# A change to a kernel

A Trainium2 kernel in raw Bass. Each change is traced through the code before it is run; then its result is given, and at the end why.

## The inputs

From the reference program:

~~~python
kernel_name = 'mk_flamingo_gated_d2_seqx_r4_70f2af'
~~~

The reference program's inputs, by name, type and shape:

~~~text
x: float32 [4, 512, 256]
ctx_1024: float32 [4, 64, 256]
mask_1x1xSxS2_ik0: int32 [1, 1, 512, 64]
g_xattn: float32 [2]
g_ffn: float32 [2]
L0_xattn_Wq: float32 [256, 256]
L0_xattn_Wk: float32 [256, 256]
L0_xattn_Wv: float32 [256, 256]
L0_xattn_Wo: float32 [256, 256]
L0_ffn_Wr: float32 [256, 8]
L0_ffn_br: float32 [8]
L0_ffn_W1: float32 [8, 256, 1024]
L0_ffn_b1: float32 [8, 1024]
L0_ffn_W2: float32 [8, 1024, 512]
L0_ffn_b2: float32 [8, 512]
L0_ffn_W3: float32 [8, 512, 256]
L0_ffn_b3: float32 [8, 256]
L1_xattn_Wq_w: float32 [256, 256]
L1_xattn_Wq_b: float32 [256]
L1_xattn_Wk_w: float32 [256, 256]
L1_xattn_Wk_b: float32 [256]
L1_xattn_Wv_w: float32 [256, 256]
L1_xattn_Wv_b: float32 [256]
L1_xattn_Wo_w: float32 [256, 256]
L1_xattn_Wo_b: float32 [256]
L1_ffn_gate_w: float32 [2, 256]
L1_ffn_w1: float32 [2, 256, 1024]
L1_ffn_b1: float32 [2, 1024]
L1_ffn_w2: float32 [2, 1024, 256]
L1_ffn_b2: float32 [2, 256]
L1_ffn_sw1: float32 [256, 1024]
L1_ffn_sb1: float32 [1024]
L1_ffn_sw2: float32 [1024, 256]
L1_ffn_sb2: float32 [256]
~~~

## The kernel

This version passes the check below. Parts that the changes do not touch are left out, as marked.

~~~python
import numpy as np
from contextlib import ExitStack
import concourse.bass as bass
from concourse import mybir
F32 = mybir.dt.float32
F32R = mybir.dt.float32r
BF16 = mybir.dt.bfloat16
I32 = mybir.dt.int32
ALU = mybir.AluOpType
ACT = mybir.ActivationFunctionType
AX = mybir.AxisListType
B, S, D = 4, 512, 256
# ... lines 13 to 15 left out
P = 128
T = B * S
NT = T // P
# ... lines 19 to 22 left out
E0, F1, F2 = 8, 1024, 512
E1, FH = 2, 1024
M1, M2, MH = F1 // P, F2 // P, FH // P
SLOT = 256
HALVES = SLOT // P
SLOTS0 = T // SLOT + E0 - 1
# ... lines 29 to 34 left out
BITS = 4
HIDDEN_BANKS = (2, 3, 6, 7)
# ... lines 37 to 44 left out
def normalise(nc, pool, mv, half, tmp, rstd, shift, step, count):
    def link(ins):
# ... lines 47 to 49 left out
        pool.wait_ge(step, count)
    link(nc.gpsimd.tensor_scalar(half, mv[:, :, 1], EPS, -0.5, ALU.add, ALU.mult))
    for _ in range(3):
# ... lines 53 to 58 left out
def normalise_on_vector(nc, dve, mv, var, tmp, rstd, shift, step, q):
    count = 7 * q
    def link(ins):
# ... lines 62 to 64 left out
        dve.wait_ge(step, count)
# ... lines 66 to 89 left out
def sigmoid_attention(nc, k, io):
# ... lines 91 to 93 left out
    LAST = len(NORMS) - 1
# ... lines 95 to 97 left out
    with ctx:
        def sb(name, shape, dt=F32):
            return ctx.enter_context(nc.sbuf_tensor(f"a_{name}", shape, dt))
# ... lines 101 to 122 left out
        warm = sb("warm", [P, 1])
# ... lines 124 to 129 left out
        wh_ok, wl_ok, kp_done, kT_ok, odd_ok, kzh_ok, kzl_ok = (
            sem(n) for n in ("wh_ok", "wl_ok", "kp_done", "kT_ok", "odd_ok", "kzh_ok", "kzl_ok"))
# ... lines 132 to 150 left out
        ps = k["ps"]
        block = ctx.enter_context(nc.Block(no_gpsimd_drain=True))
        @block.sync
        def _(sp):
# ... lines 155 to 179 left out
        def _(pool):
# ... lines 181 to 222 left out
            for q in range(1, LAST):
# ... lines 224 to 232 left out
                else:
# ... lines 234 to 237 left out
                    if b == 1:
# ... lines 239 to 242 left out
                        pool.dma_start(ex, k["xs0"][bass.ds(e * T, SLOT), :].rearrange("(t p) d -> p t d", p=P)).then_inc(ex_ld, 16)
# ... lines 244 to 246 left out
            pool.sem_inc(early.rows_out, 1)
            scatter(B - 2)
        @block.scalar
        def _(act):
            def input_hi(b):
                act.wait_ge(t1_done, b + 1)
                nc.scalar.activation(k["xT_hi"][:, b % 2], ps[:, 0:2, :], ACT.Copy).then_inc(th1_ok, 1)
            def q_hi(b):
# ... lines 255 to 257 left out
                nc.scalar.activation(qT_hi[:, b % 2], ps[:, 2:4, :], ACT.Copy).then_inc(qh_ok, 1)
# ... lines 259 to 265 left out
            def output_hi(b, c):
# ... lines 267 to 269 left out
                nc.scalar.activation(oT_hi[:, c], ps[:, 6 + c, :], ACT.Copy).then_inc(oh_ok, 1)
            act.wait_ge(i_ok, 5)
            flat = kz_hi[:].rearrange("p c b r a n -> p (c b r a n)").rearrange("p (a n) -> p a n", n=P)
            nc.scalar.activation(flat, k["ident"][:, None, :].to_broadcast([P, KZ // P, P]), ACT.Copy, scale=0.0).then_inc(kz0, 1)
            act.wait_ge(k["ctx_ld"], 16)
            nc.scalar.activation(ctx_hi[:], ctx_raw[:, :, :, None, :].to_broadcast([P, C, B, 2, KEYS]), ACT.Copy).then_inc(ctxh_ok, 1)
            act.wait_ge(wk_ld, 16)
            def weights_hi(w):
                nc.scalar.activation(w_hi[:, w], w_raw[:, w], ACT.Copy).then_inc(wh_ok, 1)
# ... lines 279 to 295 left out
            nc.scalar.activation(kT[:].rearrange("p c b n -> p c (b n)"), ps[:, 4:6, 0:B * KEYS], ACT.Copy).then_inc(kT_ok, 1)
            act.wait_ge(odd_ok, 1)
            act.wait_ge(kT_ok, 1)
            act.wait_ge(kz0, KZ_FILLS)
            def spread(j):
                for a in range(2):
                    r = slice(2 * HD * j, 2 * HD * (j + 1))
                    nc.scalar.activation(kz_hi[r, :, :, j, a, :].rearrange("p c b n -> p (c b) n"),
                                         kT[r].rearrange("p c b n -> p (c b) n"), ACT.Copy, scale=odd[r, a:a + 1]).then_inc(kzh_ok, 1)
# ... lines 305 to 309 left out
            for s in range(B + 1):
# ... lines 311 to 327 left out
                if s >= 1:
# ... lines 329 to 331 left out
                    nc.scalar.activation(xrT[:], ps[:, 0:2, :], ACT.Copy).then_inc(th2_ok, 1)
                if s < B:
                    output_hi(s, 1)
                if s == B - 1:
                    act.wait_ge(et_done, 1)
                    nc.scalar.activation(early.rows, ps[:, 5, :].rearrange("p (c n) -> p c n", c=C), ACT.Copy).then_inc(et_ok, 1)
# ... lines 338 to 342 left out
        def _(dve):
# ... lines 344 to 400 left out
            def place(b, bank):
# ... lines 402 to 462 left out
            for s in range(B + 1):
# ... lines 464 to 471 left out
                if s >= 2:
                    place(s - 2, 4 if s == B else 0)
# ... lines 474 to 486 left out
        def _(pe):
# ... lines 488 to 600 left out
            pe.wait_ge(kT_ok, 1)
# ... lines 602 to 639 left out
class EarlySlot:
# ... lines 641 to 643 left out
    def __init__(self, nc, k, sb):
# ... lines 645 to 648 left out
        self.nc, self.ps = nc, k["ps"]
        self.w1, self.w2, self.w3 = sb("w1_raw", [P, M1, C, P]), sb("w2_raw", [P, M2, M1, P]), sb("w3_raw", [P, M2, D])
        self.star, self.be = sb("star", [1, 1], I32), sb("star_be", [P, M1 + M2])
# ... lines 652 to 654 left out
        self.rows, self.h2 = k["xn"][:, HALVES:HALVES + C], k["xn"][:, TB:TB + M2]
        self.w1_ld, self.w2_ld, self.w3_ld, self.b_ld = (sem(n) for n in ("ew1_ld", "ew2_ld", "ew3_ld", "eb_ld"))
        self.done, self.gelu_ok, self.y_done, self.y_st = (sem(n) for n in ("eh_done", "eg_ok", "ey_done", "ey_st"))
        self.rows_out = sem("rows_out")
    def load(self, sp, io):
        e = sp.value_load(self.star[0:1, 0:1], min_val=0, max_val=E0 - 1)
        sp.dma_start(self.w1[:], io["W1"][bass.ds(e * P, P)]).then_inc(self.w1_ld, 16)
        sp.dma_start(self.be[:], io["b12"][:, bass.ds(e * (M1 + M2), M1 + M2)]).then_inc(self.b_ld, 16)
        sp.dma_start(self.w2[:], io["W2"][bass.ds(e * P, P)]).then_inc(self.w2_ld, 16)
        sp.dma_start(self.w3[:], io["W3"][bass.ds(e * P, P)]).then_inc(self.w3_ld, 16)
# ... lines 665 to 686 left out
    def third_layer(self, pe, parts):
        pe.wait_ge(self.w3_ld, 16)
        for j in parts:
            pe.wait_ge(self.gelu_ok, M1 + j + 1)
            for t in range(HALVES):
                last = self.nc.tensor.matmul(self.result(t), self.h2[:, j, t * P:(t + 1) * P], self.w3[:, j],
                                             start=j == 0, stop=j == M2 - 1)
                if j == M2 - 1:
                    last.then_inc(self.y_done, 1)
    def gelu(self, act, chunks):
        for m in chunks:
# ... lines 698 to 702 left out
            self.nc.scalar.activation(self.hidden(m), self.bank(m), ACT.Gelu, bias=self.be[:, m:m + 1]).then_inc(self.gelu_ok, 1)
class Head:
    AHEAD = 2
    NORMS = 2 * B
    def __init__(self, nc, k, sb, stack):
        def sem(name):
            return stack.enter_context(nc.semaphore(f"h_{name}"))
# ... lines 710 to 721 left out
    def gather(self, pool, b):
        for t in range(b * TB, (b + 1) * TB):
            pool.indirect_dma_start(out=self.k["xn"][:, t, :], out_offset=None, in_=self.k["ys0"],
                                    in_offset=bass.IndirectOffsetOnAxis(ap=self.k["back0"][:, t:t + 1], axis=0)).then_inc(self.yg_ok[b], 16)
# ... lines 726 to 741 left out
    def norm_chain(self, dve, q):
# ... lines 743 to 746 left out
        nc.vector.tensor_scalar(self.rstd[:, q].bitcast(I32), self.var[:].bitcast(I32), -0.5, float(RSQRT_SEED),
# ... lines 748 to 757 left out
def softmax_attention(nc, k, io):
# ... lines 759 to 768 left out
    with ctx:
        def sb(name, shape, dt=F32):
            return ctx.enter_context(nc.sbuf_tensor(f"s_{name}", shape, dt))
        def sem(name):
            return ctx.enter_context(nc.semaphore(f"s_{name}"))
# ... lines 774 to 782 left out
        mask_i, cap = sb("mask_i", [P, TB, KEYS], I32), sb("cap", [P, TB, KEYS])
# ... lines 784 to 803 left out
        ps = k["ps"]
# ... lines 805 to 809 left out
        def _(sp):
# ... lines 811 to 818 left out
                sp.dma_start(f32(sw1_lo(h)), k["fw"][0, E1, :, h * FH:(h + 1) * FH]).then_inc(f1_ld[h], 16)
            sp.wait_ge(s_done, NT // 2)
            for h in range(2):
                sp.dma_start(f32(sw2_lo(h)), k["fw"][1, E1, :, h * FH:(h + 1) * FH]).then_inc(f2_ld[h], 16)
        @block.gpsimd
        def _(pool):
            nc.gpsimd.memset(bo[:], 0.0).then_inc(bo0, 1)
# ... lines 826 to 832 stand in the diff
            pool.wait_ge(yg_ok[2], 16 * TB)
            head.gather(pool, 3)
            for n in range(NT + 1):
                if n < NT:
                    pool.wait_ge(mx_ok, n + 1)
                    nc.gpsimd.tensor_tensor(sc[:, n % 3], sc[:, n % 3], top[:, n % 2, :, None].to_broadcast([P, HEADS, KEYS]),
# ... lines 839 to 852 left out
        def _(act):
# ... lines 854 to 864 left out
            def transposed_hi(b, done, ok):
                act.wait_ge(done, b + 1)
                nc.scalar.activation(k["xT_hi"][:, :, b * S:(b + 1) * S], ps[:, 0:2, :], ACT.Copy).then_inc(ok, 1)
# ... lines 868 to 882 left out
            def weights_hi(w):
                nc.scalar.activation(w_hi[:, w], w_raw[:, 2 + w], ACT.Copy).then_inc(wh_ok, 1)
# ... lines 885 to 891 left out
            for h in range(2):
                act.wait_ge(f1_ld[h], 16)
                nc.scalar.activation(sw1_hi(h), f32(sw1_lo(h)), ACT.Copy).then_inc(f1h_ok, 1)
            for n in range(TICKS):
# ... lines 896 to 901 left out
                if r == 3 and 0 <= b - 1 < B:
# ... lines 903 to 905 left out
                    nc.scalar.activation(oT_hi[:], ps[:, 2:4, :], ACT.Copy).then_inc(oh_ok, 1)
                if n in ROWS_AT:
                    transposed_hi(ROWS_AT[n], t2_done, th2_ok)
                if 2 <= n < NT + 2:
# ... lines 910 to 913 left out
                    nc.scalar.activation(pT[:, :, i * P:(i + 1) * P], ps[:, 4:6, :].rearrange("p a (j q) -> p (a j) q", q=P),
                                         ACT.Copy).then_inc(pc_ok, 1)
# ... lines 916 to 921 left out
                if n == NT:
                    act.wait_ge(s_done, NT)
                    for h in range(2):
                        act.wait_ge(f2_ld[h], 16)
                        nc.scalar.activation(sw2_hi(h), f32(sw2_lo(h)), ACT.Copy).then_inc(f2h_ok, 1)
# ... lines 927 to 929 left out
        def _(dve):
# ... lines 931 to 1044 left out
        def _(pe):
# ... lines 1046 to 1198 left out
def routing_steps(nc, k, L, sb, sem):
    E = E1 if L else E0
    lg, pos, meta, xs = (k[f"{n}{L}"] for n in ("lg", "pos", "meta", "xs"))
# ... lines 1202 to 1206 left out
    if L:
        spare = k["lg0"][:].rearrange("p t e -> p (t e)").rearrange("p (n e t) -> p n e t", e=E, t=NT)
        tot, inside, upto = (spare[:, i] for i in range(3))
        place = spare[:, 3].rearrange("p e t -> p (e t)").rearrange("p (t e) -> p t e", e=E)
    else:
        tot, inside, upto = (sb(n, [P, E, NT])[:] for n in ("tot", "inside", "upto"))
        place = sb("place", [P, NT, E])[:]
# ... lines 1214 to 1220 left out
    word = sb("word", [P, E])
    posf = top
    chain_s, consts, oh_ok, pre_ok, pos_ok, scat, meta_ok = (
        sem(n) for n in ("r_chain", "consts", "oh_ok", "pre_ok", "pos_ok", "scat", "meta_ok"))
    if L:
        exp_step = sem("exp_step")
    ps = k["ps"]
    def on_pool(pool, meanwhile):
        for e in range(E):
            nc.gpsimd.memset(rank[:, e:e + 1], float(E - e)).then_inc(consts, 1)
        for j in range(T // SLOT):
            nc.gpsimd.memset(step[:, j:j + 1], float(j * SLOT)).then_inc(consts, 1)
        nc.gpsimd.memset(ones[:], 1.0).then_inc(consts, 1)
        nc.gpsimd.memset(ends[:, 0:1], 0.0).then_inc(consts, 1)
        nc.gpsimd.memset(seen[:, 0:1], 0.0).then_inc(consts, 1)
        nc.gpsimd.memset(meta[:], 0).then_inc(consts, 1)
        nc.gpsimd.memset(inside, 1.0).then_inc(consts, 1)
        pool.wait_ge(consts, E + T // SLOT + 5)
        nc.gpsimd.memset(inside[:, :, 0:1], 0.0).then_inc(consts, 1)
        meanwhile()
        pool.wait_ge(pos_ok, 1)
        for t in range(NT):
            pool.indirect_dma_start(out=xs, out_offset=bass.IndirectOffsetOnAxis(ap=pos[:, t:t + 1], axis=0),
# ... lines 1244 to 1249 left out
    def on_dve(dve, between=lambda step: None):
# ... lines 1251 to 1261 left out
        dve.wait_ge(consts, E + T // SLOT + 6)
# ... lines 1263 to 1280 left out
        link(nc.vector.scalar_tensor_tensor(out=word[:], in0=ends[:, 1:E + 1], scalar=float(1 << BITS), in1=ends[:, 0:E],
                                            op0=ALU.mult, op1=ALU.add))
        link(nc.vector.scalar_tensor_tensor(out=word[:], in0=seen[:, 0:E], scalar=float(1 << 2 * BITS), in1=word[:],
                                            op0=ALU.mult, op1=ALU.add))
        nc.vector.tensor_copy(meta[0:1, 0:E], word[0:1, :]).then_inc(meta_ok, 1)
# ... lines 1286 to 1290 left out
        link(nc.vector.tensor_tensor(place, ps[:, 0, 0:NT * E].rearrange("p (t e) -> p t e", e=E),
                                     tot.rearrange("p e t -> p t e"), ALU.add))
        link(nc.vector.tensor_tensor(place, place, oh[:], ALU.mult))
        link(nc.vector.tensor_reduce(posf[:], place, AX.X, ALU.add))
# ... lines 1295 to 1301 left out
def slots_of(nc, eng, meta, e, most):
    word = eng.value_load(meta[0:1, bass.ds(e, 1)], min_val=0, max_val=(((E0 << BITS) + most) << BITS) + most)
    why = "the table is built with these bounds"
    n0 = nc.s_assert_within(eng.snap(word & ((1 << BITS) - 1)), 0, most - 1, skip_runtime_bounds_check_because=why)
    n1 = nc.s_assert_within(eng.snap((word >> BITS) & ((1 << BITS) - 1)), 0, most, skip_runtime_bounds_check_because=why)
    v = nc.s_assert_within(eng.snap(word >> 2 * BITS), 0, E0, skip_runtime_bounds_check_because=why)
    return n0, n1, v
def experts_phase(nc, k, io):
    BL = M1 + M2
    UNIT_BITS = (E0 * T // P).bit_length() - 1
    ctx = ExitStack()
    with ctx:
        def sb(name, shape, dt=F32):
            return ctx.enter_context(nc.sbuf_tensor(f"e_{name}", shape, dt))
# ... lines 1316 to 1322 left out
        w3_hi, w3_lo = (sb(n, [P, M2, D], F32R) for n in ("w3_hi", "w3_lo"))
        w2_hi, w2_lo = (k[n][:].rearrange("p b c n -> p (b c n)").rearrange("p (m j n) -> p m j n", m=M2, j=M1) for n in ("kz_hi", "kz_lo"))
# ... lines 1325 to 1330 left out
        RING = len(HIDDEN_BANKS)
# ... lines 1332 to 1334 left out
        warm = sb("warm", [P, 2])
        be, be_next = sb("be", [P, BL]), sb("be_next", [P, BL])
# ... lines 1337 to 1339 left out
        h32 = sb("h32", [P, RING, SLOT])
        h_hi, h_lo = sb("h_hi", [P, BL, SLOT], F32R), sb("h_lo", [P, BL, SLOT], F32R)
        yo = k["xn"][:, 0:HALVES]
        b_ld, w1_ld, w3_ld, xg_ld = (sem(n) for n in ("b_ld", "w1_ld", "w3_ld", "xg_ld"))
        y_st = k["y0_st"]
# ... lines 1345 to 1347 left out
        ps, meta, xs, ys = k["ps"], k["meta0"], k["xs0"], k["ys0"]
        LAST, UNITS, BLOCKS = B - 1, T // SLOT, T // P
# ... lines 1350 to 1352 left out
        step, over = sb("r_step", [P, BLOCKS]), sb("r_over", [P, E0, BLOCKS])
        slots, some, ends, seen, ones, word = (sb(n, [P, w]) for n, w in (
            ("r_slots", E0), ("r_some", E0), ("r_ends", E0 + 1), ("r_prior", E0 + 1), ("r_ones", E0), ("r_word", E0)))
        spare, count = sb("r_spare", [P, E0]), sb("r_count", [P, SLOTS0 + 1])
        past, rowf = sb("r_past", [P, SLOTS0 + 1, E0]), sb("r_rowf", [P, SLOTS0 + 1])
        rows = sb("r_rows", [1, SLOTS0 + 1], I32)
        skip, visit, visit_ok = sb("r_skip", [P, SLOTS0 + 1, E0]), sb("r_visit", [1, SLOTS0 + 1], I32), sem("visit_ok")
        rest, full, origin = sb("r_rest", [P, E0]), sb("r_full", [P, E0]), sb("r_start", [P, 2])
        counted, early_at, early_ok = sb("r_counted", [P, SLOTS0 + 1]), sb("r_early", [1, 1], I32), sem("early_ok")
        bounds, posy = sb("r_bounds", [P, E0]), sb("r_posy", [P, NT])
# ... lines 1363 to 1373 stand in the diff
        xu = sb("xu", [P, D])
        yu, hu, w1u = sb("yu", [P, D]), sb("hu", [P, BL, P]), sb("w1u", [P, M1, C, P])
        b3u, one = sb("b3u", [1, D]), sb("one", [1, P])
        u1_ld, u2_ld, u3_ld, ux_ld, ub3_ld = sem("u1_ld"), [sem(f"u2_ld{a}") for a in range(2)], sem("u3_ld"), sem("ux_ld"), sem("ub3_ld")
        ub1_ld, ub2_ld = sem("ub1_ld"), sem("ub2_ld")
        ut_done, ug_ok, uhb_done, ugelu_ok, uy_done, uy_used = (
            sem(n) for n in ("ut_done", "ug_ok", "uhb_done", "ugelu_ok", "uy_done", "uy_used"))
# ... lines 1381 to 1387 left out
        kb_ld, kp_done, vp_done, kT_ok, kTh_ok, kTl_ok = (sem(n) for n in ("kb_ld", "kp_done", "vp_done", "kT_ok", "kTh_ok", "kTl_ok"))
# ... lines 1389 to 1394 left out
        yu_st = k["yu_st"]
        UNIT_BANK = 1
        WORDS = (2 * SLOTS0 + 2 << UNIT_BITS) - 1
        def unit_word(eng, u):
            word = eng.value_load(words[0:1, bass.ds(u, 1)], min_val=0, max_val=WORDS)
            why = "the table is built with these bounds"
            block = nc.s_assert_within(eng.snap(word & ((1 << UNIT_BITS) - 1)), 0, E0 * BLOCKS - 1, skip_runtime_bounds_check_because=why)
            place = nc.s_assert_within(eng.snap(word >> UNIT_BITS), 0, 2 * SLOTS0 + 1, skip_runtime_bounds_check_because=why)
            return block, place
        def unit_expert(eng, u):
            return eng.value_load(whose[0:1, bass.ds(u, 1)], min_val=0, max_val=E0 - 1)
        def unit_count(eng):
            return eng.value_load(meta[0:1, E0 + 2:E0 + 3], min_val=1, max_val=E0)
        block = ctx.enter_context(nc.Block(no_gpsimd_drain=True))
        @block.sync
        def _(sp):
            sp.wait_ge(meta_ok, 4)
            sp.wait_ge(early.done, M1)
            with sp.Fori(0, E0) as e:
                n0, n1, v = slots_of(nc, sp, meta, e, SLOTS0)
                with sp.If(n0 < n1):
                    sp.wait_ge(w1l_ok, v * W1Q + 1)
                    sp.dma_start(w1_raw[:], io["W1"][bass.ds(e * P, P)]).then_inc(w1_ld, 16)
                    sp.wait_ge(be_ok, v + 1)
                    sp.dma_start(be_next[:], io["b12"][:, bass.ds(e * BL, BL)]).then_inc(b_ld, 16)
                    sp.wait_ge(xg_ld, 16)
                    sp.wait_ge(early.done, BL)
                    for h in range(2):
                        sp.wait_ge(w2l_ok, v * M2 + (h + 1) * M2 // 2)
                        cols = slice(h * M2 // 2, (h + 1) * M2 // 2)
                        sp.dma_start(w2_raw[:, cols], io["W2"][bass.ds(e * P, P), cols]).then_inc(w2_ld[h], 16)
                    sp.wait_ge(w3l_ok, v + 1)
                    sp.wait_ge(early.y_done, HALVES)
                    sp.dma_start(w3_raw[:], io["W3"][bass.ds(e * P, P)]).then_inc(w3_ld, 16)
                sp.end_ifs()
            visits = sp.value_load(meta[0:1, E0:E0 + 1], min_val=1, max_val=E0)
            sp.wait_ge(be_ok, visits + 1)
            sp.dma_start(be_next[:, 0:M1], io["b12"][:, 0:M1]).then_inc(w1_ld, 16)
            sp.dma_start(be_next[:, M1:BL], io["b12"][:, M1:BL]).then_inc(b_ld, 16)
            for which in range(2):
                for f in range(E1 + 1):
                    if which and f == 0:
                        sp.wait_ge(w2l_ok, visits * M2 + M2)
# ... lines 1438 to 1443 left out
            sp.wait_ge(rows_ok, 4)
            block, _ = unit_word(sp, 0)
            sp.dma_start(xu[:], xs[bass.ds(block * P, P), :]).then_inc(ux_ld, 16)
            units = unit_count(sp)
            with sp.Fori(0, units) as u:
                e = unit_expert(sp, u)
                ahead, _ = unit_word(sp, u + 1)
                sp.wait_ge(uhb_done, u * BL + M1)
# ... lines 1452 to 1457 stand in the diff
                    sp.dma_start(w2_raw[:, cols], io["W2"][bass.ds(e * P, P), cols]).then_inc(u2_ld[a], 16)
# ... lines 1459 to 1467 stand in the diff
            def bucket_of(s):
                block = pool.value_load(rows[0:1, bass.ds(s, 1)], min_val=0, max_val=E0 * UNITS)
                return xs[bass.ds(block * SLOT, SLOT), :].rearrange("(t p) d -> p t d", p=P)
            def result_in_front_of(s):
                place = pool.value_load(result_at[0:1, bass.ds(s, 1)], min_val=0, max_val=2 * SLOTS0 + 1)
                return ys[bass.ds(place * P, SLOT), :].rearrange("(t p) d -> p t d", p=P)
            def slot(s, e=None):
# ... lines 1475 to 1477 left out
                if e is not None:
                    pool.dma_start(b3e[:], io["b3"][:, bass.ds(e * D, D)]).then_inc(b3_ld, 16)
                pool.dma_start(result_in_front_of(s), yo).then_inc(y_st, 16)
            for j in range(BLOCKS):
                nc.gpsimd.memset(step[:, j:j + 1], float(j * P)).then_inc(consts, 1)
            nc.gpsimd.memset(ones[:], 1.0).then_inc(consts, 1)
            nc.gpsimd.memset(ends[:, 0:1], 0.0).then_inc(consts, 1)
            nc.gpsimd.memset(seen[:, 0:1], 0.0).then_inc(consts, 1)
            nc.gpsimd.memset(first[:, 0:1], 0.0).then_inc(consts, 1)
# ... lines 1487 to 1492 stand in the diff
            for j in range(SLOTS0 + 1):
                nc.gpsimd.memset(count[:, j:j + 1], float(j)).then_inc(consts, 1)
            pool.wait_ge(r_pos_ok, 1)
            for t in range(LAST * TB, NT):
                pool.indirect_dma_start(out=xs, out_offset=bass.IndirectOffsetOnAxis(ap=k["pos0"][:, t:t + 1], axis=0),
                                        in_=k["xn"][:, t, :], in_offset=None).then_inc(k["scat0"], 16)
            nc.clear_and_free_semaphores(k["spent"])
            nc.gpsimd.memset(warm[:], 0.0).then_inc(zero_ok, 1)
            e = pool.value_load(early.star[0:1, 0:1], min_val=0, max_val=E0 - 1)
            pool.dma_start(b3e[:], io["b3"][:, bass.ds(e * D, D)]).then_inc(b3_ld, 16)
            pool.wait_ge(rows_ok, 1)
# ... lines 1504 to 1508 left out
            pool.sem_inc(yu_st, 16)
# ... lines 1510 to 1513 left out
            with pool.Fori(0, E0) as e:
                n0, n1, v = slots_of(nc, pool, meta, e, SLOTS0)
# ... lines 1516 to 1523 left out
            pool.dma_start(result_in_front_of(n1), yo).then_inc(y_st, 16)
            pool.wait_ge(early_ok, 1)
            place = pool.value_load(early_at[0:1, 0:1], min_val=HALVES, max_val=2 * SLOTS0)
            pool.wait_ge(y_used, HALVES)
            pool.dma_start(ys[bass.ds(place * P, SLOT), :].rearrange("(t p) d -> p t d", p=P), early.y).then_inc(early.y_st, 16)
            pool.wait_ge(gate_ok, 1)
            pool.wait_ge(need_ok, 1)
            needs = [pool.value_load(meta[0:1, E0 + 3 + b:E0 + 4 + b], min_val=0, max_val=E0) for b in range(Head.AHEAD)]
# ... lines 1532 to 1538 stand in the diff
        @block.scalar
        def _(act):
            def slot(s, v=None):
                for m in range(BL):
                    act.wait_ge(hb_done, s * BL + m + 2)
                    act.wait_ge(hl_ok, s * BL + m + 1)
                    nc.scalar.activation(h32[:, m % RING], ps[:, HIDDEN_BANKS[m % RING], 0:SLOT], ACT.Gelu,
                                         bias=be[:, m:m + 1]).then_inc(gelu_ok, 1)
                    if v is not None and m in W2_AT:
# ... lines 1548 to 1550 left out
                        nc.scalar.activation(w2_hi[:, i], w2_raw[:, i], ACT.Copy).then_inc(w2h_ok, 1)
                    if v is not None and m == W3_AT:
                        act.wait_ge(w3_ld, 16 * v + 16)
                        act.wait_ge(y_done, (s + 1) * HALVES + 1)
                        nc.scalar.activation(w3_hi[:], w3_raw[:], ACT.Copy).then_inc(w3h_ok, 1)
                    if m == M1 - 1:
                        transposed(s + 1)
            def transposed(s):
                act.wait_ge(gt_done, s + 1)
# ... lines 1560 to 1566 stand in the diff
                    w = slice(h * Q1, (h + 1) * Q1)
                    nc.scalar.activation(w1_hi[:, w], w1_raw[:, w], ACT.Copy).then_inc(w1h_ok, 1)
            early.gelu(act, range(early.SPLIT, BL))
            act.wait_ge(zero_ok, 1)
            first_weights(0)
            transposed(0)
            act.wait_ge(meta_ok, 4)
            with act.Fori(0, E0) as e:
                n0, n1, v = slots_of(nc, act, meta, e, SLOTS0)
                with act.If(n0 < n1):
                    nc.scalar.activation(warm[:, 1:2], warm[:, 0:1], ACT.Gelu)
                    act.wait_ge(be_ok, v + 2)
                    slot(n0, v)
                    with act.If(n0 + 1 < n1):
                        with act.Fori(n0 + 1, n1) as s:
                            slot(s)
                    act.end_ifs()
                    first_weights(v + 1)
                act.end_ifs()
# ... lines 1586 to 1597 stand in the diff
                    if m == M1:
                        act.wait_ge(ub2_ld, 16 * u + 16)
                    act.wait_ge(uhb_done, u * BL + BL + m + 1)
                    nc.scalar.activation(hu[:, m], ps[:, HIDDEN_BANKS[m % RING], 0:P], ACT.Gelu,
# ... lines 1602 to 1612 stand in the diff
                dve.wait_ge(gh_ok, s + 1)
                nc.vector.tensor_tensor(gT_lo[:], ps[:, 0, :].rearrange("p (c n) -> p c n", c=C), f32(gT_hi[:]),
                                        ALU.subtract).then_inc(gl_ok, 1)
            def finish(s, loads):
                dve.wait_ge(b3_ld, 16 * loads)
                dve.wait_ge(y_st, 16 * s)
# ... lines 1619 to 1621 left out
            def slot(s, v, first):
                for m in range(BL):
                    n = s * BL + m
                    dve.wait_ge(gelu_ok, n + 1 + RING)
                    nc.vector.tensor_copy(h_hi[:, m], h32[:, m % RING]).then_inc(hh_ok, 1)
                    dve.wait_ge(hh_ok, n + 1)
                    nc.vector.tensor_tensor(h_lo[:, m], h32[:, m % RING], f32(h_hi[:, m]), ALU.subtract).then_inc(hl_ok, 1)
                    if m == FINISH_AT and not first:
                        finish(s, v + 2)
                    if first:
                        for i in W2_LOW_AT.get(m, ()):
                            dve.wait_ge(w2h_ok, v * M2 + i + 1)
# ... lines 1634 to 1639 left out
            for start, by in ((hl_ok, RING), (w1l_ok, 1), (w2l_ok, M2), (w3l_ok, 1), (be_ok, 1)):
                dve.sem_inc(start, by)
# ... lines 1642 to 1651 left out
            dve.wait_ge(consts, CONSTS)
            link(nc.vector.tensor_tensor(rest[:], ps[:, 1, TB * E0:(TB + 1) * E0], early.gap[:], ALU.add))
            link(nc.vector.tensor_tensor(over[:], rest[:, :, None].to_broadcast([P, E0, BLOCKS]),
                                         step[:, None, :].to_broadcast([P, E0, BLOCKS]), ALU.is_gt))
# ... lines 1656 to 1662 left out
            link(nc.vector.scalar_tensor_tensor(out=word[:], in0=ends[:, 1:E0 + 1], scalar=float(1 << BITS), in1=ends[:, 0:E0],
                                                op0=ALU.mult, op1=ALU.add))
            link(nc.vector.scalar_tensor_tensor(out=word[:], in0=seen[:, 0:E0], scalar=float(1 << 2 * BITS), in1=word[:],
                                                op0=ALU.mult, op1=ALU.add))
            nc.vector.tensor_copy(meta[0:1, 0:E0], word[0:1, :]).then_inc(meta_ok, 1)
# ... lines 1668 to 1673 left out
            link(nc.vector.scalar_tensor_tensor(out=counted[:], in0=count[:], scalar=origin[:, 0:1], in1=count[:], op0=ALU.is_ge, op1=ALU.add))
            link(nc.vector.tensor_scalar(spare[:], full[:], -1.0, float(UNITS), ALU.mult, ALU.add))
            link(nc.vector.tensor_tensor(past[:], count[:, :, None].to_broadcast([P, SLOTS0 + 1, E0]),
                                         ends[:, None, 1:E0 + 1].to_broadcast([P, SLOTS0 + 1, E0]), ALU.is_ge))
            link(nc.vector.tensor_tensor(skip[:], past[:], spare[:, None, :].to_broadcast([P, SLOTS0 + 1, E0]), ALU.mult))
            link(nc.vector.tensor_reduce(rowf[:], skip[:], AX.X, ALU.add))
            link(nc.vector.tensor_tensor(rowf[:], rowf[:], counted[:], ALU.add))
            nc.vector.tensor_copy(rows[:], rowf[0:1, :]).then_inc(rows_ok, 1)
            link(nc.vector.tensor_tensor(skip[:], past[:], half[:, None, :].to_broadcast([P, SLOTS0 + 1, E0]), ALU.mult))
            link(nc.vector.tensor_reduce(rowf[:], skip[:], AX.X, ALU.add))
            link(nc.vector.scalar_tensor_tensor(out=rowf[:], in0=counted[:], scalar=float(HALVES), in1=rowf[:], op0=ALU.mult, op1=ALU.add))
            nc.vector.tensor_scalar(result_at[:, 1:SLOTS0 + 2], rowf[0:1, :], float(HALVES), None, ALU.add).then_inc(rows_ok, 1)
            link(nc.vector.tensor_tensor(past[:], past[:], some[:, None, :].to_broadcast([P, SLOTS0 + 1, E0]), ALU.mult))
# ... lines 1687 to 1689 left out
            link(nc.vector.tensor_tensor_scan(first[:, 1:E0 + 1], ones[:], blocks[:], 0.0, ALU.mult, ALU.add))
            link(nc.vector.tensor_scalar(word_u[:], count[:, 0:E0], float(BLOCKS), float(HALVES << UNIT_BITS), ALU.mult, ALU.add))
            link(nc.vector.scalar_tensor_tensor(out=word_u[:], in0=full[:], scalar=float(HALVES + (HALVES << UNIT_BITS)), in1=word_u[:],
                                                op0=ALU.mult, op1=ALU.add))
            link(nc.vector.scalar_tensor_tensor(out=word_u[:], in0=first[:, 0:E0], scalar=float(1 << UNIT_BITS), in1=word_u[:],
                                                op0=ALU.mult, op1=ALU.add))
# ... lines 1696 to 1705 stand in the diff
                                         bounds[:, None, :].to_broadcast([P, NT, E0]), ALU.is_ge))
            link(nc.vector.tensor_tensor(after[:], after[:], spare[:, None, :].to_broadcast([P, NT, E0]), ALU.mult))
            link(nc.vector.tensor_reduce(gone[:], after[:], AX.X, ALU.add))
            link(nc.vector.tensor_scalar(gone[:], gone[:], -float(P), float(SLOT), ALU.mult, ALU.add))
            link(nc.vector.tensor_tensor(posy[:], posy[:], gone[:], ALU.add))
            nc.vector.tensor_copy(k["back0"][:], posy[:]).then_inc(rows_ok, 1)
# ... lines 1712 to 1734 left out
            with dve.Fori(0, E0) as e:
                n0, n1, v = slots_of(nc, dve, meta, e, SLOTS0)
                with dve.If(n0 < n1):
# ... lines 1738 to 1743 left out
                    dve.wait_ge(gelu_ok, n1 * BL + RING)
# ... lines 1745 to 1756 left out
            for m in range(C):
                last = nc.vector.tensor_scalar(kT.rearrange("p (b c n) -> p b c n", b=B, c=C)[:, :, m, :],
                                               ps[:, UNIT_BANK, m * B * KEYS:(m + 1) * B * KEYS].rearrange("p (b n) -> p b n", b=B),
                                               bk[:, m:m + 1], None, ALU.add)
            last.then_inc(kT_ok, 1)
            dve.wait_ge(kT_ok, 1)
# ... lines 1763 to 1784 left out
        def _(pe):
# ... lines 1786 to 1792 left out
            def slot(s, v):
                pe.wait_ge(gl_ok, s + 1)
                for m in range(M1):
                    if m % Q1 == 0:
                        pe.wait_ge(w1l_ok, W1Q * v + m // Q1 + 2)
                    pe.wait_ge(gelu_ok, s * BL + m + 1)
                    for c in range(C):
                        last = mm3(nc, ps[:, HIDDEN_BANKS[m % RING], 0:SLOT], w1_hi[:, m, c], w1_lo[:, m, c], gT_hi[:, c], gT_lo[:, c], c == 0, c == C - 1)
                    last.then_inc(hb_done, 1)
                transpose_slot(s + 1)
                for m in range(M2):
                    pe.wait_ge(gelu_ok, s * BL + M1 + m + 1)
                    out = ps[:, HIDDEN_BANKS[m % RING], 0:SLOT]
                    if m == 0:
                        pe.wait_ge(w2h_ok, v * M2 + 1)
                        for j in range(M1):
                            pe.wait_ge(hl_ok, s * BL + j + 1 + RING)
                            nc.tensor.matmul(out, w2_hi[:, m, j], h_hi[:, j], start=j == 0, stop=False)
                            nc.tensor.matmul(out, w2_hi[:, m, j], h_lo[:, j], start=False, stop=False)
                    pe.wait_ge(w2l_ok, (v + 1) * M2 + m + 1)
# ... lines 1813 to 1819 left out
                pe.wait_ge(y_used, HALVES * s + 2)
                for j in range(M2):
                    pe.wait_ge(hl_ok, s * BL + M1 + j + 1 + RING)
                    for t in range(HALVES):
                        r = slice(t * P, (t + 1) * P)
                        last = mm3(nc, ps[:, 4 + t, 0:D], h_hi[:, M1 + j, r], h_lo[:, M1 + j, r], w3_hi[:, j], w3_lo[:, j], j == 0, j == M2 - 1)
                        if j == M2 - 1:
# ... lines 1827 to 1833 stand in the diff
            ranked, below, ones = ps[:, 1, 0:TB * E0].rearrange("p (t e) -> p t e", e=E0), k["below"][:], k["ones_b"][:]
            nc.tensor.matmul(ps[:, 1, TB * E0:(TB + 1) * E0], ones, k["r_seen"], start=True, stop=False)
            for i in range(TB):
                nc.tensor.matmul(ps[:, 1, TB * E0:(TB + 1) * E0], ones, r_oh[:, i], start=False, stop=i == TB - 1)
            rank_rows(nc, ranked, below, ones, r_oh[:], k["r_seen"], k["r_base"]).then_inc(r_ranked, 1)
            for m in range(M2):
                early.second_layer(pe, m)
            pe.wait_ge(meta_ok, 4)
            transpose_slot(0)
            early.third_layer(pe, range(M2))
            pe.wait_ge(visit_ok, 1)
            total = pe.value_load(meta[0:1, E0 + 1:E0 + 2], min_val=1, max_val=SLOTS0)
            with pe.Fori(0, total) as s:
                v = pe.value_load(visit[0:1, bass.ds(s, 1)], min_val=0, max_val=E0 - 1)
                slot(s, v)
            def transpose_unit(u):
                pe.wait_ge(ux_ld, 16 * u + 16)
                for c in range(C):
                    last = nc.tensor.transpose(ps[:, 0, c * P:(c + 1) * P], xu[:, c * P:(c + 1) * P], k["ident"][:])
# ... lines 1853 to 1858 stand in the diff
                    last = nc.tensor.matmul(ps[:, UNIT_BANK, m * B * KEYS:(m + 1) * B * KEYS], k["w_raw"][:, 0, c, m * P:(m + 1) * P],
                                            k["ctx_raw"][:, c].rearrange("p b n -> p (b n)"), start=c == 0, stop=c == C - 1)
            last.then_inc(kp_done, 1)
            pe.wait_ge(y_used, HALVES * total + HALVES)
            pe.wait_ge(twice_ok, 1)
            for b in range(B):
# ... lines 1865 to 1868 left out
            units = unit_count(pe)
            with pe.Fori(0, units) as u:
                pe.wait_ge(ug_ok, u + 1)
                pe.wait_ge(u1_ld, 16 * u + 16)
                for m in range(M1):
                    pe.wait_ge(ugelu_ok, u * BL + m + 1)
                    for c in range(C):
                        last = nc.tensor.matmul(ps[:, HIDDEN_BANKS[m % RING], 0:P], w1u[:, m, c], guT[:, c], start=c == 0, stop=c == C - 1)
                    last.then_inc(uhb_done, 1)
                transpose_unit(u + 1)
                for m in range(M2):
                    if m % (M2 // 2) == 0:
                        pe.wait_ge(u2_ld[m // (M2 // 2)], 16 * u + 16)
                    pe.wait_ge(ugelu_ok, u * BL + M1 + m + 1)
                    for j in range(M1):
                        if m == 0:
                            pe.wait_ge(ugelu_ok, u * BL + j + 1 + RING)
                        last = nc.tensor.matmul(ps[:, HIDDEN_BANKS[m % RING], 0:P], w2_raw[:, m, j], hu[:, j], start=j == 0, stop=j == M1 - 1)
                    last.then_inc(uhb_done, 1)
                pe.wait_ge(u3_ld, 16 * u + 16)
                pe.wait_ge(uy_used, u + 1)
                pe.wait_ge(kT_ok, 1)
                for j in range(M2):
                    pe.wait_ge(ugelu_ok, u * BL + M1 + j + 1 + RING)
                    nc.tensor.matmul(ps[:, UNIT_BANK, 0:D], hu[:, M1 + j], w3_raw[:, j], start=j == 0, stop=False)
                pe.wait_ge(ub3_ld, 16 * u + 16)
                nc.tensor.matmul(ps[:, UNIT_BANK, 0:D], one[:], b3u[:], start=False, stop=True).then_inc(uy_done, 1)
def last_ffn_phase(nc, k, io, out):
    FF = E1 + 1
    UNITS = T // SLOT
    PB = UNITS // B
    ctx = ExitStack()
    with ctx:
        def sb(name, shape, dt=F32):
            return ctx.enter_context(nc.sbuf_tensor(f"f_{name}", shape, dt))
        def sem(name):
            return ctx.enter_context(nc.semaphore(f"f_{name}"))
# ... lines 1906 to 1930 left out
        RING = len(HIDDEN_BANKS)
# ... lines 1932 to 1934 left out
        b_ld, wh_ok, wl_ok, xg_ld, y_st, got, x_ok, o_st = (
            sem(n) for n in ("b_ld", "wh_ok", "wl_ok", "xg_ld", "y_st", "got", "x_ok", "o_st"))
# ... lines 1937 to 1940 left out
        ps, meta, xs, ys = k["ps"], k["meta1"], k["xs1"], k["ys1"]
# ... lines 1942 to 1948 left out
        def _(sp):
# ... lines 1950 to 1960 left out
        def _(pool):
            def slot(s):
                pool.wait_ge(gt_done, s + 1)
                pool.dma_start(xg, xs[bass.ds((s + 1) * SLOT, SLOT), :].rearrange("(t p) d -> p t d", p=P)).then_inc(xg_ld, 16)
                pool.wait_ge(y_used, HALVES * (s + PB) + HALVES + 2)
                pool.dma_start(ys[bass.ds(s * SLOT, SLOT), :].rearrange("(t p) d -> p t d", p=P), yo).then_inc(y_st, 16)
            route.pool(pool, lambda: nc.gpsimd.memset(tick[:], 0.0).then_inc(tick_ok, 1))
            pool.dma_start(ys[SLOTS1 * SLOT:(SLOTS1 + 1) * SLOT, :].rearrange("(t p) d -> p t d", p=P), yg[:, 0:HALVES, :]).then_inc(y_st, 16)
            pool.dma_start(xg, xs[0:SLOT, :].rearrange("(t p) d -> p t d", p=P)).then_inc(xg_ld, 16)
            pool.wait_ge(route.meta_ok, 2)
            for e in range(E1):
                n0, n1, _ = slots_of(nc, pool, meta, e, SLOTS1)
# ... lines 1973 to 1976 left out
            pool.wait_ge(y_st, n1 * 16 + 16)
# ... lines 1978 to 1981 left out
            for t in range(NT):
                if t % 4 == 0 and t:
                    pool.wait_ge(got, 16 * t)
                pool.indirect_dma_start(out=yg[:, t, :], out_offset=None, in_=ys,
                                        in_offset=bass.IndirectOffsetOnAxis(ap=k["pos1"][:, t:t + 1], axis=0)).then_inc(got, 16)
        @block.scalar
        def _(act):
            def weights_hi(n):
                act.wait_ge(w_ld[n % LOADS], 16 * (n // LOADS + 1))
                hi, lo = parts(n)
                nc.scalar.activation(hi, f32(lo), ACT.Copy).then_inc(wh_ok, 1)
            def hidden(q, f, between=lambda m: None):
                for m in range(MH):
                    act.wait_ge(hb_done, q * MH + m + 1)
                    act.wait_ge(hl_ok, q * MH + m + 1)
                    nc.scalar.activation(h32[:, m % RING], ps[:, HIDDEN_BANKS[m % RING], 0:SLOT], ACT.Relu,
                                         bias=b1[:, f * MH + m:f * MH + m + 1]).then_inc(relu_ok, 1)
                    between(m)
            def transposed(s):
                act.wait_ge(gt_done, s + 1)
                nc.scalar.activation(gT_hi[:], ps[:, 0, :].rearrange("p (c n) -> p c n", c=C), ACT.Copy).then_inc(gh_ok, 1)
            act.sem_inc(relu_ok, RING)
# ... lines 2004 to 2008 left out
            for e in range(E1):
                n0, n1, _ = slots_of(nc, act, meta, e, SLOTS1)
# ... lines 2011 to 2018 left out
        def _(dve):
# ... lines 2020 to 2032 left out
            def hidden(q, between=lambda m: None):
                for m in range(MH):
                    n = q * MH + m
                    dve.wait_ge(relu_ok, n + 1 + RING)
                    nc.vector.tensor_copy(h_hi[:, m], h32[:, m % RING]).then_inc(hh_ok, 1)
                    dve.wait_ge(hh_ok, n + 1)
                    nc.vector.tensor_tensor(h_lo[:, m], h32[:, m % RING], f32(h_hi[:, m]), ALU.subtract).then_inc(hl_ok, 1)
# ... lines 2040 to 2051 left out
            dve.sem_inc(hl_ok, RING)
            dve.sem_inc(y_used, 2)
# ... lines 2054 to 2072 left out
            for e in range(E1):
                n0, n1, _ = slots_of(nc, dve, meta, e, SLOTS1)
                with dve.If(n0 < n1):
                    with dve.Fori(n0, n1) as s:
                        hidden(s + PB)
                        transposed(s + 1)
                        dve.wait_ge(y_st, 16 * s + 16)
# ... lines 2080 to 2095 left out
            dve.sem_inc(x_ok, 1)
        @block.tensor
        def _(pe):
# ... lines 2099 to 2105 left out
            def unit(q, f, xh, xl, between=lambda: None):
                for m in range(MH):
                    pe.wait_ge(relu_ok, q * MH + m + 1)
                    w = slice(m * P, (m + 1) * P)
                    for c in range(C):
                        last = mm3(nc, ps[:, HIDDEN_BANKS[m % RING], 0:SLOT], *w1(f, c, w), xh(c), xl(c), c == 0, c == C - 1)
                    last.then_inc(hb_done, 1)
                between()
                for t in range(HALVES):
                    pe.wait_ge(y_used, HALVES * q + t + 1)
                    r = slice(t * P, (t + 1) * P)
                    for j in range(MH):
                        if t == 0:
                            pe.wait_ge(hl_ok, q * MH + j + 1 + RING)
                        last = mm3(nc, ps[:, 4 + t, 0:D], h_hi[:, j, r], h_lo[:, j, r], *w2(f, j), j == 0, j == MH - 1)
                    last.then_inc(y_done, 1)
            def shared(q, u):
                unit(q, E1, lambda c: k["xT_hi"][:, c, bass.ds(u * SLOT, SLOT)],
                     lambda c: k["xT_lo"][:, c, bass.ds(u * SLOT, SLOT)])
# ... lines 2125 to 2138 left out
            for e in range(E1):
                n0, n1, _ = slots_of(nc, pe, meta, e, SLOTS1)
# ... lines 2141 to 2147 left out
def build(nc, io, out):
    ctx = ExitStack()
    with ctx:
        def sb(name, shape, dt=F32):
            return ctx.enter_context(nc.sbuf_tensor(name, shape, dt))
        k = {
            "ps": ctx.enter_context(nc.psum_tensor("psum", [P, 8, 512], F32)),
# ... lines 2155 to 2163 left out
            "pos0": sb("pos0", [P, NT], I32), "pos1": sb("pos1", [P, NT], I32),
            "meta0": sb("meta0", [1, E0 + 5], I32), "meta1": sb("meta1", [1, E1 + 1], I32),
        }
        k["spent"] = []
        table = k["lg1"][:].rearrange("p t e -> p (t e)")
        k["r_rank"] = table[:, 0:E0]
        k["r_seen"], k["r_base"] = (table[:, a:a + E0 // 2].bitcast(BF16) for a in (E0, 2 * E0))
        k["back0"] = k["pos1"]
        k["scat0"], k["y0_st"], k["yu_st"] = (ctx.enter_context(nc.semaphore(n)) for n in ("scat0", "y0_st", "yu_st"))
        k["wa_ld"], k["ctx_ld"] = (ctx.enter_context(nc.semaphore(n)) for n in ("wa_ld", "ctx_ld"))
        k["fw"] = nc.dram_tensor("fw", (2, E1 + 1, P, 2 * FH), F32, kind="Internal").ap()
        for n, rows in (("xs0", E0 * T + SLOT), ("ys0", (SLOTS0 + 2) * SLOT), ("xs1", (SLOTS1 + 1) * SLOT), ("ys1", (SLOTS1 + 1) * SLOT)):
# ... lines 2176 to 2180 left out
        with ExitStack() as outer:
            def osb(name, shape, dt=F32):
                return outer.enter_context(nc.sbuf_tensor(name, shape, dt))
            k["zeros"] = osb("zeros", [P, 1024 // P * D])
            k["early"] = EarlySlot(nc, k, osb)
            with ExitStack() as inner:
                def isb(name, shape, dt=F32):
                    return inner.enter_context(nc.sbuf_tensor(name, shape, dt))
# ... lines 2189 to 2200 left out
def kernel(**inputs):
# ... lines 2202 to 2216 left out
    arrays = {
# ... lines 2218 to 2228 left out
        "W2": column_blocks(split_rows(a["L0_ffn_W2"])).reshape(E0 * P, M2, M1, P),
# ... lines 2230 to 2247 left out
~~~

## The check

Each version is built for the chip and then run in the instruction-level simulator with its race detector on. The run must end, and the outputs must be finite and agree with the reference within bounds. A version can fail by a data race, a semaphore race, a deadlock, NaN or inf, wrong values, a read of memory that it has not written, or a refusal by the build. The simulator fills memory that was never written with NaN and refuses most reads of bytes that still belong to an earlier tile.

## Change 1, to the kernel above

~~~diff
--- before.py
+++ after.py
@@ -826,7 +826,7 @@
             nc.gpsimd.memset(gate[:], 0.0).then_inc(gate_ok, 1)
             pool.wait_ge(gate_ok, 1)
             units = pool.value_load(k["meta0"][0:1, E0 + 2:E0 + 3], min_val=1, max_val=E0)
-            pool.wait_ge(k["yu_st"], units * 16 + 16)
+            pool.wait_ge(k["yu_st"], units * 16 + 32)
             nc.gpsimd.tensor_tensor(gate[:, 1:2], gate[:, 0:1], gate[:, 0:1], ALU.add).then_inc(gate_ok, 1)
             pool.wait_ge(gate_ok, 2)
             head.gather(pool, 2)
@@ -1363,11 +1363,12 @@
         after, gone = sb("r_after", [P, NT, E0]), sb("r_gone", [P, NT])
         consts, r_link, r_oh_ok, r_ranked, r_pos_ok, meta_ok, rows_ok = (
             sem(n) for n in ("consts", "r_link", "r_oh_ok", "r_ranked", "r_pos_ok", "meta_ok", "rows_ok"))
-        CONSTS = BLOCKS + SLOTS0 + 1 + E0 + 8
+        CONSTS = BLOCKS + SLOTS0 + 1 + E0 + 9
         blocks, half, first, upto, word_u = (sb(n, [P, w]) for n, w in (
             ("r_blocks", E0), ("r_half", E0), ("r_first", E0 + 1), ("r_upto", E0 + 1), ("r_wordu", E0)))
         mine, theirs, wordf = sb("r_mine", [P, E0 + 2, E0]), sb("r_theirs", [P, E0 + 2, E0]), sb("r_wordf", [P, E0 + 2])
-        words, whose = (sb(n, [1, E0 + 2], I32) for n in ("r_words", "r_whose"))
+        shifted, whose = sb("r_words", [1, E0 + 3], I32), sb("r_whose", [1, E0 + 2], I32)
+        words = shifted[:, 1:]
         result_at = sb("r_result", [1, SLOTS0 + 2], I32)
         beu1, beu2 = sb("beu1", [P, M1]), sb("beu2", [P, M2])
         guT = sb("guT", [P, C, P])
@@ -1452,6 +1453,7 @@
                 sp.dma_start(w1u[:], io["W1"][bass.ds(e * P, P)]).then_inc(u1_ld, 16)
                 sp.wait_ge(uhb_done, u * BL + M1 + 1)
                 sp.dma_start(beu1[:], io["b12"][:, bass.ds(e * BL, M1)]).then_inc(ub1_ld, 16)
+                sp.dma_start(xu[:], xs[bass.ds(ahead * P, P), :]).then_inc(ux_ld, 16)
                 for a in range(2):
                     sp.wait_ge(uhb_done, u * BL + M1 + (a + 1) * M2 // 2)
                     cols = slice(a * M2 // 2, (a + 1) * M2 // 2)
@@ -1459,9 +1461,7 @@
                 sp.wait_ge(uy_done, u + 1)
                 sp.dma_start(w3_raw[:], io["W3"][bass.ds(e * P, P)]).then_inc(u3_ld, 16)
                 sp.dma_start(beu2[:], io["b12"][:, bass.ds(e * BL + M1, M2)]).then_inc(ub2_ld, 16)
-                sp.wait_ge(ut_done, u + 1)
                 sp.dma_start(b3u[:], io["b3"][0:1, bass.ds(e * D, D)]).then_inc(ub3_ld, 16)
-                sp.dma_start(xu[:], xs[bass.ds(ahead * P, P), :]).then_inc(ux_ld, 16)
             sp.wait_ge(fw_st, 16 * 2 * (E1 + 1))
         @block.gpsimd
         def _(pool):
@@ -1487,6 +1487,7 @@
             nc.gpsimd.memset(upto[:, 0:1], 0.0).then_inc(consts, 1)
             nc.gpsimd.memset(result_at[:], 0).then_inc(consts, 1)
             nc.gpsimd.memset(meta[:], 0).then_inc(consts, 1)
+            nc.gpsimd.memset(shifted[:, 0:1], 0).then_inc(consts, 1)
             nc.gpsimd.memset(one[:], 1.0).then_inc(consts, 1)
             for e in range(E0):
                 nc.gpsimd.memset(bounds[:, e:e + 1], float((e + 1) * T)).then_inc(consts, 1)
@@ -1532,7 +1533,7 @@
             pool.wait_ge(y_st, n1 * 16 + 16)
             pool.wait_ge(early.y_st, 16)
             for b in range(Head.AHEAD):
-                pool.wait_ge(yu_st, needs[b] * 16 + 16)
+                pool.wait_ge(yu_st, needs[b] * 16 + 32)
                 nc.gpsimd.tensor_tensor(gate[:, 1:2], gate[:, 0:1], gate[:, 0:1], ALU.add).then_inc(gate_ok, 1)
                 pool.wait_ge(gate_ok, b + 2)
                 head.gather(pool, b)
@@ -1560,7 +1561,6 @@
                 nc.scalar.activation(gT_hi[:], ps[:, 0, :].rearrange("p (c n) -> p c n", c=C), ACT.Copy).then_inc(gh_ok, 1)
             act.sem_inc(gelu_ok, RING)
             act.sem_inc(ugelu_ok, RING)
-            act.sem_inc(uy_used, 1)
             def first_weights(v):
                 act.wait_ge(w1_ld, 16 * v + 16)
                 for h in range(1, W1Q):
@@ -1586,12 +1586,21 @@
             def unit_transposed(u):
                 act.wait_ge(ut_done, u + 1)
                 nc.scalar.activation(guT[:], ps[:, 0, 0:C * P].rearrange("p (c n) -> p c n", c=C), ACT.Copy).then_inc(ug_ok, 1)
+            def result_before(u):
+                word = act.value_load(shifted[0:1, bass.ds(u, 1)], min_val=0, max_val=WORDS)
+                place = nc.s_assert_within(act.snap(word >> UNIT_BITS), 0, 2 * SLOTS0 + 1, skip_runtime_bounds_check_because="the table is built with these bounds")
+                act.wait_ge(kT_ok, 1)
+                act.wait_ge(uy_done, u + 1)
+                act.wait_ge(yu_st, 16 * u + 16)
+                nc.scalar.activation(yu[:], ps[:, UNIT_BANK, 0:D], ACT.Copy).then_inc(uy_used, 1)
+                act.wait_ge(uy_used, u + 1)
+                act.dma_start(ys[bass.ds(place * P, P), :], yu[:]).then_inc(yu_st, 16)
             unit_transposed(0)
             act.wait_ge(rows_ok, 4)
+            act.wait_ge(y_st, 16)
             units = unit_count(act)
+            nc.scalar.activation(warm[:, 1:2], warm[:, 0:1], ACT.Gelu)
             with act.Fori(0, units) as u:
-                _, place = unit_word(act, u)
-                nc.scalar.activation(warm[:, 1:2], warm[:, 0:1], ACT.Gelu)
                 for m in range(BL):
                     if m == 0:
                         act.wait_ge(ub1_ld, 16 * u + 16)
@@ -1602,11 +1611,9 @@
                                          bias=beu1[:, m:m + 1] if m < M1 else beu2[:, m - M1:m - M1 + 1]).then_inc(ugelu_ok, 1)
                     if m == M1 - 1:
                         unit_transposed(u + 1)
-                act.wait_ge(uy_done, u + 2)
-                act.wait_ge(yu_st, 16 * u + 16)
-                nc.scalar.activation(yu[:], ps[:, UNIT_BANK, 0:D], ACT.Copy).then_inc(uy_used, 1)
-                act.wait_ge(uy_used, u + 2)
-                act.dma_start(ys[bass.ds(place * P, P), :], yu[:]).then_inc(yu_st, 16)
+                    if m == RING - 1:
+                        result_before(u)
+            result_before(units)
         @block.vector
         def _(dve):
             def transposed(s):
@@ -1696,10 +1703,10 @@
             link(nc.vector.tensor_tensor(mine[:], count[:, 0:E0 + 2, None].to_broadcast([P, E0 + 2, E0]),
                                          upto[:, None, 0:E0].to_broadcast([P, E0 + 2, E0]), ALU.is_equal))
             link(nc.vector.tensor_tensor(mine[:], mine[:], half[:, None, :].to_broadcast([P, E0 + 2, E0]), ALU.mult))
-            for of_e, table in ((word_u[:], words), (count[:, 0:E0], whose)):
+            for of_e, table in ((word_u[:], words), (count[:, 0:E0], whose[:])):
                 link(nc.vector.tensor_tensor(theirs[:], mine[:], of_e[:, None, :].to_broadcast([P, E0 + 2, E0]), ALU.mult))
                 link(nc.vector.tensor_reduce(wordf[:], theirs[:], AX.X, ALU.add))
-                nc.vector.tensor_copy(table[:], wordf[0:1, :]).then_inc(rows_ok, 1)
+                nc.vector.tensor_copy(table, wordf[0:1, :]).then_inc(rows_ok, 1)
             link(nc.vector.tensor_scalar(spare[:], blocks[:], -1.0, float(BLOCKS), ALU.mult, ALU.add))
             link(nc.vector.tensor_copy(posy[:], k["pos0"][:]))
             link(nc.vector.tensor_tensor(after[:], posy[:, :, None].to_broadcast([P, NT, E0]),
@@ -1827,7 +1834,7 @@
                             last.then_inc(y_done, 1)
             pe.sem_inc(hb_done, 1)
             pe.sem_inc(y_done, HALVES + 1)
-            pe.sem_inc(uhb_done, BL)
+            pe.sem_inc(uhb_done, M1)
             pe.sem_inc(uy_done, 1)
             early.first_layer(pe, range(early.SPLIT, M1))
             pe.wait_ge(r_oh_ok, 1)
@@ -1853,6 +1860,8 @@
                 last.then_inc(ut_done, 1)
             pe.wait_ge(gl_ok, total + 1)
             transpose_unit(0)
+            pe.wait_ge(ut_done, 1)
+            pe.sem_inc(uhb_done, M2)
             pe.wait_ge(k["wa_ld"], 32)
             for m in range(C):
                 for c in range(C):
~~~

### Trace

1. Hunks in order.
 - Softmax Pool: the `yu_st` threshold rises from `units * 16 + 16` to `+ 32`.
 - `CONSTS` goes from `+ 8` to `+ 9`. `words` becomes `shifted[:, 1:]` of a `[1, E0 + 3]` tensor.
 - SP units loop: the `xu` load (`ux_ld`) moves up behind `uhb_done >= u * BL + M1 + 1`. The wait on `ut_done` goes.
 - Pool: one added memset of `shifted[:, 0:1]`.
 - Pool gathers: `needs[b] * 16 + 32`.
 - ACT: the initial `uy_used` increment is removed.
 - ACT: `result_before(u)` replaces the end-of-trip store. It touches `shifted`, `kT_ok`, `uy_done`, `yu_st`, bank 1, `yu` and `ys`. A wait on `y_st` is added and the Gelu warm-up leaves the loop.
 - DVE: `table` becomes an AP.
 - PE: `uhb_done` starts at M1, and M2 is added after `transpose_unit(0)`.

2. Constants count. The Pool memsets are BLOCKS of `step`, then `ones`, `ends`, `seen`, `first`, `upto`, `result_at`, `meta`, `shifted`, `one` (nine), E0 of `bounds` and SLOTS0 + 1 of `count`. The sum is BLOCKS + SLOTS0 + 1 + E0 + 9, equal to the new `CONSTS`. DVE passes `dve.wait_ge(consts, CONSTS)` only after all of them.

3. Table shift. `shifted` has 11 elements and `words` covers elements 1 to 10. The copy `tensor_copy(table, wordf[0:1, :])` has 10 elements on each side. With at most 8 units, SP reads `words[u + 1]` up to index 8, which is `shifted[9]`, in bounds. ACT reads `shifted[u]` for u = 0..8. `shifted[0]` is the Pool zero, and `shifted[u]` is `words[u - 1]`, the word of the unit before, as wanted. ACT's `rows_ok >= 4` covers both writers: the fourth increment (`rows`, `result_at`, `words`, `whose`) comes from DVE after its wait on `consts`. Slicing an AP with `bass.ds` is a form the kernel already uses on `xs`, though there in DRAM.

4. `uhb_done` with M1 = 8, M2 = 4, BL = 12. It starts at 8. SP trip 0 waits for 8 and loads `w1u`, then waits for 9. PE does `transpose_unit(0)`, `pe.wait_ge(ut_done, 1)` and `pe.sem_inc(uhb_done, M2)`, giving 12. ACT's first unit wait is 0 + 12 + 0 + 1 = 13, met by chunk 0 of layer 1. That matches the old base. The `sem_inc` is a sequencer act, so it could outrun the transposes, but the wait on `ut_done`, incremented by the last transpose itself, stands in front of it.

5. Is `xu` overwritten while it is still read? Trip 0: the load of unit 1 waits for 9, which needs `ut_done` 1, so unit 0 is transposed. Trip 1: the wait is 21. Unit 0's first layer gives 13 to 20, then PE issues `transpose_unit(1)`, then layer-2 chunk 0 gives 21. The Trainium skill (TensorE) states that matmuls start and complete in program order, so 21 implies that the transposes, themselves matmuls in transpose mode, have finished. A middle trip u behaves alike. Counts: the first load gives `ux_ld` 16 and trip u gives 16(u + 2), which is what `transpose_unit(u + 1)` waits for. Closed.

6. Does the removed `ut_done` wait leave `b3u` open? `sp.wait_ge(uy_done, u + 1)` still precedes its load. With base 1, that is the end of unit u - 1, whose last matmul reads `b3u`. `w3_raw` and `beu2` are behind the same wait. Closed.

7. Could SP and PE wait on each other? Trip 0's `w2_raw` loads wait for 10 and 12, now met after `transpose_unit(0)`. PE reaches that transpose after `gl_ok` and `ux_ld` 16, and SP issues that `xu` load before its units loop. In trip u >= 1, PE's `transpose_unit(u + 1)` needs SP past u * 12 + 9, met by unit u - 1. No cycle.

8. `result_before(0)` at m = 3 of unit 0. It waits for `kT_ok` 1, `uy_done` 1 (the PE base) and `yu_st` 16 (the Pool `sem_inc`). It reads bank 1, makes `uy_used` 1, and stores to place 0, so `yu_st` becomes 32. PE's third layer of unit 0 waits for `uy_used` 1, formerly given in advance and now given by this read. PE's layer 1 needs neither, so ACT does reach m = 3. `kT_ok` comes from DVE after `kp_done`, which PE issues before its loop. No cycle.

9. Does that dummy read collide in bank 1? PE wrote the K projection there. DVE reads it out in C operations, and `kT_ok` hangs on the last. ACT reads after that, and PE's next printed write to the bank waits for `uy_used`. The lines 1865 to 1868 that precede PE's loop are left out, so their bank is not shown. The columns 0 to 255 hold finite data: the K projection writes `ps[:, UNIT_BANK, m * B * KEYS:(m + 1) * B * KEYS]` for m = 0 and 1, so those columns were written before.

10. Does the dummy store race in `ys`? Place 0 is rows 0 to 127. Pool's slot 0 stores `yo` to `result_at[0]` = 0, rows 0 to 255. The added `act.wait_ge(y_st, 16)` orders the two. Could slot 1's store help to fill 16 early? `finish` waits `y_st >= 16 * s` before it renews `yo`, so slot 0's store has landed before slot 1's. Real results start at HALVES: `result_at[:, 1:]` adds HALVES and `word_u` adds HALVES shifted. The rows written by the dummy are therefore scratch.

11. Middle and last trip. `result_before(u)` waits for `uy_done` u + 1, which is unit u - 1's output, and for `yu_st` 16u + 16, the store before it, so `yu` is free. `uy_used` becomes u + 1, the value PE wants for unit u. After the loop, `result_before(units)` waits for `units + 1` and stores the last unit. `yu_st` ends at 16 * units + 32. A gather needing n units needs 16 + 16 + 16n, equal to the new thresholds in both phases. The stores are serial, so no partial DMA count can satisfy a threshold.

12. ACT no longer waits for the output at the end of a trip. Can Gelu of unit u + 1 overwrite `hu[:, 0]` while unit u's layers read it? Its wait on `uhb_done` (u + 1) * 12 + 13 is a layer-1 chunk of unit u + 1, behind all of unit u's matmuls on PE. In-order completion closes it. `beu1` is reloaded after layer-2 chunk 0, which needs all layer-1 Gelus (`u * BL + j + 1 + RING`). `guT` is unchanged: `unit_transposed(u + 1)` stays at m = 7.

13. The Gelu warm-up writes `warm[:, 1:2]`, which no printed line reads. Copy is in every table set by the Trainium skill (ScalarE), so `result_before` in the loop cannot displace Gelu. DVE's `table` operands keep engine and shape.

14. Weighing: every count shifted by one has its partner. The riskiest access is the dummy store to `ys` place 0 together with its bank 1 read. `act.wait_ge(y_st, 16)` and `act.wait_ge(kT_ok, 1)` close these. The early `xu` reload is closed by the split `uhb_done` base. The forecast is a pass, with the left-out lines 1865 to 1868 and AP slicing in SBUF as the remaining risk.

Verdict before the run: it passes the check (chance of passing: 86 in 100).

### Result

The version passed the check. It also gave the right result on a Trainium2 chip.

## Why change 1 passed

A near version failed with a data race:

~~~text
PsumBankConflict: PSUM bank conflict (core 0): DVE READ(psum) and the earlier Activation READ(psum) both use PSUM bank 1, partitions 0-31, and nothing orders them: the earlier instruction is Activation instruction #216 and engine DVE is only synchronized with Activation instructions through #209.
Prior Instruction I-2476 : ACT Activation wait:S[yu_st]>=R[Activation_tmp_2438] out=[dt.float32@e_yu_set:[[256, 128], [1, 256]]] in=[dt.float32@psum_set+512:[[4096, 128], [1, 256]], 0, 1, 0] func=ActivationFunctionType.Copy  update:S[e_uy_used]++1
[cut]
~~~

From that version to this one:

~~~diff
--- before.py
+++ after.py
@@ -1590,4 +1590,5 @@
                 word = act.value_load(shifted[0:1, bass.ds(u, 1)], min_val=0, max_val=WORDS)
                 place = nc.s_assert_within(act.snap(word >> UNIT_BITS), 0, 2 * SLOTS0 + 1, skip_runtime_bounds_check_because="the table is built with these bounds")
+                act.wait_ge(kT_ok, 1)
                 act.wait_ge(uy_done, u + 1)
                 act.wait_ge(yu_st, 16 * u + 16)
~~~

The easiest break was the dummy read at m = 3 of unit 0, in `result_before(0)`. It copies `ps[:, UNIT_BANK, 0:D]`, bank 1, while the K projection sits there. Its other waits are met by starting credits: `pe.sem_inc(uy_done, 1)` and `pool.sem_inc(yu_st, 16)`. Neither says anything about DVE, whose `tensor_scalar` operations read the same bank into `kT`. The line that orders them is `act.wait_ge(kT_ok, 1)`, since `last.then_inc(kT_ok, 1)` hangs on the last of those reads.

The near version differs only by that line. Its message names I-2476, an Activation Copy waiting on `yu_st`, reading `psum_set+512` into `e_yu_set` and updating `e_uy_used`: exactly this read. It conflicts with a DVE read of bank 1, partitions 0-31. The DVE instruction is cut from the message; the `kT` `tensor_scalar` is likely.

The deciding rule stands in the message and in the Trainium skill's PSUM page: two engines need ordering on one bank and quadrant even for two reads. That page reports error 1004 and mostly wrong data for colliding reads. The near version on a chip: not run. Before the change, ACT's first bank 1 read here waited for `uy_done` 2, behind PE's `pe.wait_ge(kT_ok, 1)`.

The trace in hindsight. Step 9 decided it: it names DVE's bank 1 reads and the `kT_ok` increment on the last of them. Step 14 ranks that wait among the closing lines.



Step 8's "after `kp_done`" rests on a DVE wait in left-out lines. Step 9 leaves lines 1865 to 1868 open, and step 14 adds slicing in SBUF. The pass settles that the checker found no conflict or deadlock there and that the build takes the slice; the chip run gave the right result.

To carry over. When a drained result is moved a trip later, so that its first pass runs on starting credits, check that pass's dummy read against every earlier user of the PSUM bank. Another engine's read of the same bank and quadrant needs an ordering wait too.
